# A change to a kernel

A Trainium2 kernel in raw Bass. Each change is traced through the code before it is run; then its result is given, and at the end why.

## The inputs

From the reference program:

~~~python
kernel_name = 'mk_vit_tower_d4_tok_img768_r4_cced93'
~~~

The reference program's inputs, by name, type and shape:

~~~text
x: float32 [4, 32, 128, 128]
L0_tok_conv_w: float32 [128, 32, 8, 8]
L0_tok_conv_b: float32 [128]
L0_tok_ln1_g: float32 [2, 128]
L0_tok_ln1_b: float32 [2, 128]
L0_tok_qkv_w: float32 [2, 128, 1536]
L0_tok_out_w: float32 [2, 512, 128]
L0_tok_out_b: float32 [2, 128]
L0_tok_ln2_g: float32 [2, 128]
L0_tok_ln2_b: float32 [2, 128]
L0_tok_ff1_w: float32 [2, 128, 512]
L0_tok_ff1_b: float32 [2, 512]
L0_tok_ff2_w: float32 [2, 512, 128]
L0_tok_ff2_b: float32 [2, 128]
L0_tok_lnf_g: float32 [128]
L0_tok_lnf_b: float32 [128]
L0_tok_head_w: float32 [128, 192]
L0_tok_head_b: float32 [192]
L0_attn_conv_w: float32 [12, 3, 16, 4]
L0_attn_conv_b: float32 [12, 3, 16]
L0_attn_mem_Wq: float32 [4, 16, 16]
L0_attn_mem_Wk: float32 [4, 16, 16]
L0_attn_mem_Wv: float32 [4, 128, 16]
L0_attn_mem_Wg_w: float32 [4, 1, 16]
L0_attn_mem_Wg_b: float32 [4, 1]
L0_attn_mem_Wout: float32 [4, 16, 128]
L0_attn_gate_w: float32 [384, 192]
L0_attn_router_w: float32 [12, 192]
L0_attn_router_b: float32 [12]
L0_attn_mixg_w: float32 [192, 192]
L0_attn_mixg_b: float32 [192]
L0_attn_mix_w: float32 [192, 192]
L0_attn_mix_b: float32 [192]
L0_ffn_w_fc: float32 [768, 192]
L0_ffn_b_fc: float32 [768]
L0_ffn_w_proj: float32 [192, 768]
L0_ffn_b_proj: float32 [192]
L0_ffn_alpha_e: float32 [3]
L0_ffn_alpha_r: float32 [3]
L1_attn_w_qkv: float32 [192, 576]
L1_attn_w_proj: float32 [192, 192]
L1_attn_b_proj: float32 [192]
L1_ffn_gate_w: float32 [8, 192]
L1_ffn_w1: float32 [8, 192, 768]
L1_ffn_b1: float32 [8, 768]
L1_ffn_w2: float32 [8, 768, 192]
L1_ffn_b2: float32 [8, 192]
L2_attn_w0: float32 [192, 512]
L2_attn_w1: float32 [512, 192]
L2_attn_w2: float32 [192, 512]
L2_ffn_ln_w: float32 [192]
L2_ffn_w_router: float32 [192, 16]
L2_ffn_wi: float32 [16, 192, 768]
L2_ffn_wo: float32 [16, 768, 192]
L3_attn_w_qkv: float32 [576, 192]
L3_attn_b_qkv: float32 [576]
L3_attn_w_out: float32 [192, 192]
L3_attn_b_out: float32 [192]
L3_ffn_ln_gamma: float32 [192]
L3_ffn_ln_beta: float32 [192]
L3_ffn_router_w: float32 [192, 8]
L3_ffn_w1: float32 [8, 192, 768]
L3_ffn_w2: float32 [8, 768, 192]
~~~

## The kernel

This version passes the check below. Parts that the changes do not touch are left out, as marked.

~~~python
from contextlib import ExitStack, contextmanager
import numpy as np
import concourse.bass as bass
from concourse import mybir
from concourse.alu_op_type import AluOpType as ALU
F32 = mybir.dt.float32
U32, I32 = mybir.dt.uint32, mybir.dt.int32
ACT = mybir.ActivationFunctionType
AX = mybir.AxisListType
P = 128
B, N = 4, 256
T = B * N
NT = T // P
TPB = N // P
D = 192
HF = D // 2
DT = 128
HD = 16
NH = 12
SLOT = 32
HG = 3
LM = 64
FF = 768
FT = FF // P
BLOCKS = (2 * T + 8 * (P - 1)) // P
assert BLOCKS >= (T + 16 * (P - 1)) // P
BANK = 512
NB = 8
class Steps:
    def __init__(self, eng, sem):
        self.eng, self.sem, self.n = eng, sem, 0
    def mark(self, ins):
        ins.then_inc(self.sem, 1)
        self.n += 1
        return self.n
    def then(self, ins):
        self.eng.wait_ge(self.sem, self.mark(ins))
class Jobs:
    def __init__(self, core, sems, order, banks=None):
        self.core, self.sems, self.order = core, sems, order
        self.banks = banks or list(range(NB))
        self.index = {key: k for k, (key, _) in enumerate(order)}
        assert len(self.index) == len(order)
    def bank(self, key):
        return self.core.bank[self.banks[self.index[key] % len(self.banks)]]
    def taken(self, key):
        k = self.index[key]
        who = self.order[k][1]
        count = sum(1 for _, w in self.order[:k + 1] if w == who)
        return (self.sems["vector_took"] if who == "v" else self.sems["scalar_took"]), count
    def bank_free(self, pe, key):
        k = self.index[key] - len(self.banks)
        if k >= 0:
            pe.wait_ge(*self.taken(self.order[k][0]))
    def ready(self, key):
# ... lines 56 to 71 stand in the diff
    def __init__(self, nc, ctx):
        self.nc, self.ctx = nc, ctx
        self.psum = ctx.enter_context(nc.psum_tensor("psum", [P, NB, BANK], F32))
        self.bank = [self.psum[:, i, :] for i in range(NB)]
        self.counter = 0
    def uid(self):
        self.counter += 1
        return self.counter
    def sb(self, name, shape, scope=None):
        return (scope or self.ctx).enter_context(self.nc.sbuf_tensor(name, shape, F32))
    def allocate(self):
        self.H = self.sb("residual", [P, NT, D])
        self.XN = self.sb("normed", [P, NT, D])
        self.XT = self.sb("normedT", [HF, 2, T])
        self.ident = self.sb("ident", [P, P])
        self.eps = self.sb("eps", [P, 2])
        self.eps5, self.eps6 = self.eps[:, 0:1], self.eps[:, 1:2]
        self.rows = self.sb("rows", [P, ROW_LEN])
        self.cols = self.sb("cols", [P, COL_LEN])
        self.ffn_b0 = self.sb("ffn_b0", [P, FT])
        self.ffn_b1 = self.sb("ffn_b1", [P, D])
        self.pick_top = self.sb("pick_top", [P, NT])
        self.rank = self.sb("rank", [P, 16])
        self.zero_row, self.full, self.tri = self.sb("zero_row", [P, D]), self.sb("full", [P, P]), self.sb("tri", [P, P])
        self.before = self.sb("before", [P, 16, 16])
        self.multiples = self.sb("multiples", [P, BLOCKS])
        self.rows_zeroed = self.ctx.enter_context(self.nc.semaphore("rows_zeroed"))
        names = ["scattered"] + [f"stored{n}" for n in range(4)] + [f"back{n}" for n in range(4)]
        self.soft = {n: self.ctx.enter_context(self.nc.semaphore(n)) for n in names}
        self.soft_at = {n: 0 for n in names}
        self.block_rows = self.nc.dram_tensor("block_rows", (BLOCKS * P, D), F32, kind="Internal").ap()
        self.block_outs = self.nc.dram_tensor("block_outs", (BLOCKS * P, D), F32, kind="Internal").ap()
        self.rows_in = self.ctx.enter_context(self.nc.semaphore("rows_in"))
        self.cols_in = self.ctx.enter_context(self.nc.semaphore("cols_in"))
        self.weights_in, self.tile = {}, {}
    def allocate_weights(self, names, scope):
        for name in names:
            self.tile[name] = self.sb(name, list(self.w[name].shape), scope)
            self.weights_in[name] = self.ctx.enter_context(self.nc.semaphore(name + "_in"))
    def load_weights(self, sp, names):
        for name in names:
            tile, src = self.tile[name], self.w[name]
            sp.dma_start(tile[tuple(slice(None) for _ in src.shape)], src).then_inc(self.weights_in[name], 16)
    def row(self, name):
        at, n = ROW_AT[name]
        return self.rows[:, at:at + n]
    def col(self, name):
        at, n = COL_AT[name]
        return self.cols[:, at:at + n]
def halves(width):
    return [(0, DT)] if width == DT else [(0, HF), (HF, HF)]
def norm_and_turn(c, X, XN, XT, width, eps, gain=None, shift=None, sync=None):
    nc = c.nc
    parts = halves(width)
    HT = NT // 2
    with ExitStack() as mem:
        stats = mem.enter_context(nc.sbuf_tensor(f"stats{c.uid()}", [P, NT, 6], F32))
        mv = mem.enter_context(nc.sbuf_tensor(f"mv{c.uid()}", [P, NT, 2], F32))
        rstd = mem.enter_context(nc.sbuf_tensor(f"rstd{c.uid()}", [P, 2, NT], F32))
        spare = mem.enter_context(nc.sbuf_tensor(f"spare{c.uid()}", [P, 1], F32))
        with stage(nc, JOB_SEMS + "stats_done moments_done std_ready row_normed") as (block, s):
# ... lines 133 to 137 left out
            def _(dve):
# ... lines 139 to 145 left out
                for g in range(2):
# ... lines 147 to 149 left out
                    for t in range(HT * g, HT * g + HT):
                        nc.vector.tensor_scalar(XN[:, t, 0:width], X[:, t, 0:width], mv[:, t, 0:1], rstd[:, 1, t:t + 1],
                                                ALU.subtract, ALU.mult).then_inc(s["row_normed"], 1)
                for g, p in jobs.by("v"):
                    n = parts[p][1]
                    dve.wait_ge(*jobs.ready((g, p)))
                    dst, src = XT[0:n, p, g * BANK:(g + 1) * BANK], jobs.bank((g, p))[0:n, :]
                    if gain is None:
# ... lines 158 to 162 left out
            def _(act):
                nc.scalar.activation(spare[:, :], c.eps5, ACT.Sqrt)
# ... lines 165 to 168 left out
                for g, p in jobs.by("s"):
                    n = parts[p][1]
                    act.wait_ge(*jobs.ready((g, p)))
                    dst, src = XT[0:n, p, g * BANK:(g + 1) * BANK], jobs.bank((g, p))[0:n, :]
                    if gain is None:
# ... lines 174 to 178 left out
            def _(pe):
                for g, p in [key for key, _ in order]:
                    lo, n = parts[p]
                    pe.wait_ge(s["row_normed"], HT * (g + 1))
                    for i in range(HT):
                        last = pe.transpose(jobs.bank((g, p))[0:n, i * P:(i + 1) * P],
                                            XN[:, HT * g + i, lo:lo + n], c.ident[:, :])
                    last.then_inc(s["product_ready"], 1)
def tokenizer_patches(c, w):
    nc = c.nc
    STEPS = 16
    with ExitStack() as mem:
# ... lines 191 to 237 left out
def tokenizer_attention(c, layer):
# ... lines 239 to 242 left out
    with ExitStack() as mem:
# ... lines 244 to 252 left out
        ctx = sb("ctxbd", [P, B, M4, P])
# ... lines 254 to 261 left out
        order += [(("ctx", b), "v") for b in range(B)]
# ... lines 263 to 267 left out
        with stage(nc, JOB_SEMS + "kmax_ready ctx_zero q_exped q_normed pool_step") as (block, s):
            jobs = Jobs(c, s, order)
            @block.gpsimd
            def _(pool):
                nc.gpsimd.memset(ctx[:, :, :, :], 0.0).then_inc(s["ctx_zero"], 1)
# ... lines 273 to 275 left out
            def _(pe):
# ... lines 277 to 279 left out
                for key, _ in order:
# ... lines 281 to 303 left out
                    elif kind == "ctx":
# ... lines 305 to 311 left out
                    elif kind == "att":
                        _, b, h = key
                        pe.wait_ge(*jobs.taken(("ctx", b)))
                        for i in range(2):
                            m = 2 * h + i
                            last = pe.matmul(bank[:, i * N:(i + 1) * N], ctx[:, b, m, :],
# ... lines 318 to 353 left out
            def _(dve):
# ... lines 355 to 388 left out
                for b in range(B):
                    dve.wait_ge(*jobs.ready(("ctx", b)))
                    for h in range(2):
                        r = slice(h * DH, (h + 1) * DH)
                        last = nc.vector.tensor_tensor(
                            ctx[r, b, :, r], jobs.bank(("ctx", b)).rearrange("p (m d) -> p m d", m=M4)[r, :, r],
# ... lines 395 to 409 left out
def tokenizer_ffn(c, layer):
# ... lines 411 to 413 left out
    with ExitStack() as mem:
        hid = mem.enter_context(nc.sbuf_tensor(f"tokhid{layer}", [P, M4, T], F32))
        order = [(("h", m, g), "s") for g in range(2) for m in range(M4)] + [(("out", g), "v") for g in range(2)]
        with stage(nc, JOB_SEMS) as (block, s):
# ... lines 418 to 437 left out
            def _(act):
                for key in jobs.by("s"):
                    _, m, g = key
                    act.wait_ge(*jobs.ready(key))
                    b = c.col(f"tok_ff1_b{layer}")[:, m:m + 1]
# ... lines 443 to 448 left out
def tokenizer_head(c):
    nc = c.nc
    order = [(("head", t), "v") for t in range(0, NT, 2)]
    with stage(nc, JOB_SEMS) as (block, s):
# ... lines 453 to 462 left out
        def _(dve):
            for key in jobs.by("v"):
                t = key[1]
                dve.wait_ge(*jobs.ready(key))
                nc.vector.tensor_tensor(c.H[:, t:t + 2, :], jobs.bank(key)[:, 0:2 * D].rearrange("p (t d) -> p t d", t=2),
                                        c.row("head_b").unsqueeze(1).to_broadcast([P, 2, D]),
                                        ALU.add).then_inc(s["vector_took"], 1)
def prepare(c):
    nc = c.nc
    with stage(nc, "ident_zero ident_ready tri_full before_full") as (block, s):
# ... lines 473 to 479 left out
        def _(dve):
            nc.vector.memset(c.eps5, 1e-5)
# ... lines 482 to 508 left out
def add_rows(c, dve, step, jobs, s, name, bias=None):
    nc = c.nc
    for t in range(0, NT, 2):
        dve.wait_ge(*jobs.ready((name, t)))
        h, p = c.H[:, t:t + 2, :], jobs.bank((name, t))[:, 0:2 * D].rearrange("p (t d) -> p t d", t=2)
        if bias is None:
# ... lines 515 to 518 left out
def gated_convolutions(c):
    nc = c.nc
    with ExitStack() as mem:
        def sb(name, shape):
            return mem.enter_context(nc.sbuf_tensor(name, shape, F32))
        gateT, valueT, headT = sb("gateT", [HF, 2, T]), sb("valueT", [HF, 2, T]), sb("headT", [HF, 2, T])
        memT = sb("memT", [MD, T])
        channels_out = nc.dram_tensor("gated_channels", (D, T), F32, kind="Internal").ap()
        channels_back = nc.dram_tensor("convolved_channels", (D, T), F32, kind="Internal").ap()
        convolve_and_remember(c, gateT, valueT, headT, memT, channels_out, channels_back)
        mix_channels(c, headT, memT, channels_back)
def convolve_and_remember(c, gateT, valueT, headT, memT, channels_out, channels_back):
# ... lines 531 to 533 left out
    with ExitStack() as mem:
# ... lines 535 to 562 left out
        with stage(nc, names) as (block, s):
# ... lines 564 to 586 left out
            def _(pe):
                for name in EARLY:
                    pe.wait_ge(c.weights_in[name], 16)
                for key, _ in order:
                    kind, bank = key[0], jobs.bank(key)
                    jobs.bank_free(pe, key)
                    if kind in ("gate", "value", "head"):
# ... lines 594 to 596 left out
                        for k in range(2):
                            last = pe.matmul(bank[0:HF, :], w[:, k, lo:lo + HF], c.XT[:, k, g * BANK:(g + 1) * BANK],
# ... lines 599 to 636 left out
            def _(act):
# ... lines 638 to 649 left out
                for m in range(2):
                    for g in range(2):
                        act.wait_ge(*jobs.ready(("head", m, g)))
                        nc.scalar.activation(headT[:, m, g * BANK:(g + 1) * BANK], jobs.bank(("head", m, g))[0:HF, :],
                                             ACT.Sigmoid, bias=c.col("router_b")[0:HF, m:m + 1]).then_inc(s["scalar_took"], 1)
# ... lines 655 to 708 left out
            def _(dve):
                step = Steps(dve, s["vector_step"])
                dve.wait_ge(c.cols_in, 16)
                taps = c.col("conv_taps").rearrange("p (q j k) -> p q j k", q=PAIRS, j=3)
                bias = c.col("conv_bias").rearrange("p (q j) -> p q j", q=PAIRS)
# ... lines 714 to 727 left out
                for j in range(3):
# ... lines 729 to 737 left out
                    for n in range(max(map(len, chains))):
                        for q in range(PAIRS):
# ... lines 740 to 744 left out
                            if k is None:
# ... lines 746 to 755 left out
def mix_channels(c, headT, memT, channels_back):
    nc = c.nc
    with ExitStack() as mem:
# ... lines 759 to 761 left out
        with stage(nc, JOB_SEMS + "channels_in weighted gated") as (block, s):
# ... lines 763 to 786 left out
            def _(act):
                for key in jobs.by("s"):
                    _, m, g = key
                    act.wait_ge(*jobs.ready(key))
                    nc.scalar.activation(gateT[:, m, g * BANK:(g + 1) * BANK], jobs.bank(key)[0:HF, :], ACT.Sigmoid,
                                         bias=c.col("mixg_b")[0:HF, m:m + 1]).then_inc(s["scalar_took"], 1)
# ... lines 793 to 807 left out
def mask_entangled_ffn(c, pool, step):
# ... lines 809 to 827 left out
    step.mark(nc.gpsimd.tensor_tensor(c.ffn_b0[:, :], c.col("ffn_b_fc"), c.coef_hid[:, :, 0], ALU.mult))
# ... lines 829 to 831 left out
def entangled_ffn(c):
    nc = c.nc
    with ExitStack() as mem:
        hid = mem.enter_context(nc.sbuf_tensor("ffn_hidden", [P, FT, T], F32))
        order = [(("h", m, g), "s") for g in range(2) for m in range(FT)] + [(("out", t), "v") for t in range(0, NT, 2)]
        with stage(nc, JOB_SEMS) as (block, s):
            jobs = Jobs(c, s, order)
            @block.tensor
            def _(pe):
                for key, _ in order:
                    bank = jobs.bank(key)
                    jobs.bank_free(pe, key)
                    if key[0] == "h":
                        _, m, g = key
                        for k in range(2):
                            last = pe.matmul(bank, c.tile["ffn_fcT"][:, k, m * P:(m + 1) * P], c.XT[:, k, g * BANK:(g + 1) * BANK],
                                             start=(k == 0), stop=(k == 1))
                    else:
                        pe.wait_ge(*jobs.taken(("h", FT - 1, key[1] // 4)))
                        for i in range(2):
                            t = key[1] + i
                            for m in range(FT):
                                last = pe.matmul(bank[:, i * D:(i + 1) * D], hid[:, m, t * P:(t + 1) * P],
                                                 c.tile["ffn_proj"][:, m, :], start=(m == 0), stop=(m == FT - 1))
                    last.then_inc(s["product_ready"], 1)
            @block.scalar
            def _(act):
                for key in jobs.by("s"):
                    _, m, g = key
                    act.wait_ge(*jobs.ready(key))
                    nc.scalar.activation(hid[:, m, g * BANK:(g + 1) * BANK], jobs.bank(key), ACT.Gelu_apprx_tanh,
                                         bias=c.ffn_b0[:, m:m + 1]).then_inc(s["scalar_took"], 1)
            @block.vector
            def _(dve):
                add_rows(c, dve, Steps(dve, s["vector_step"]), jobs, s, "out", c.ffn_b1[:, :])
# ... lines 867 to 870 left out
def nystrom_attention(c):
    nc = c.nc
    with ExitStack() as mem:
        def sb(name, shape):
            return mem.enter_context(nc.sbuf_tensor(name, shape, F32))
        c.Vtok = sb("nys_Vtok", [P, NT, D])
        c.k1T = sb("nys_k1T", [P, PAIRS, T])
        c.W = sb("nys_W", [P, COMBOS, HD])
        c.QL, c.KL = sb("nys_QL", [P, HG, B * LM]), sb("nys_KL", [P, HG, B * LM])
        with ExitStack() as early:
            c.QT, c.KTok = c.sb("nys_QT", [P, HG, T], early), c.sb("nys_KT_feat", [P, HG, T], early)
            nystrom_project(c)
            nystrom_token_kernels(c)
        c.KT, c.V, c.VT = (sb(n, [P, COMBOS, P]) for n in ("nys_KT", "nys_inv", "nys_invT"))
        nystrom_landmark_kernel(c)
        nystrom_invert(c)
        nystrom_apply(c)
def nystrom_project(c):
    nc = c.nc
    order = [(("qk", m, g), "s") for m in range(2 * HG) for g in range(2)] + [(("v", t), "v") for t in range(0, NT, 2)]
    with stage(nc, JOB_SEMS) as (block, s):
        jobs = Jobs(c, s, order)
        @block.tensor
        def _(pe):
            for key, _ in order:
                bank = jobs.bank(key)
                jobs.bank_free(pe, key)
                if key[0] == "qk":
                    _, m, g = key
                    for k in range(2):
                        last = pe.matmul(bank, c.tile["nys_qk"][:, k, m * P:(m + 1) * P], c.XT[:, k, g * BANK:(g + 1) * BANK],
                                         start=(k == 0), stop=(k == 1))
                else:
                    for i in range(2):
                        t = key[1] + i
                        for k in range(2):
                            last = pe.matmul(bank[:, i * D:(i + 1) * D], c.XT[:, k, t * P:(t + 1) * P], c.tile["nys_v"][:, k, :],
# ... lines 908 to 932 left out
def nystrom_landmark_kernel(c):
    nc = c.nc
    with ExitStack() as mem:
# ... lines 936 to 1023 left out
def nystrom_token_kernels(c):
    nc = c.nc
    with ExitStack() as mem:
# ... lines 1027 to 1159 left out
def nystrom_invert(c):
# ... lines 1161 to 1163 left out
    with ExitStack() as mem:
# ... lines 1165 to 1167 left out
        R = sb("inv_rest", [P, COMBOS, P])
# ... lines 1169 to 1238 left out
def nystrom_apply(c):
    nc = c.nc
    with ExitStack() as mem:
# ... lines 1242 to 1245 left out
        with stage(nc, JOB_SEMS + "z_zero") as (block, s):
# ... lines 1247 to 1288 left out
            def _(dve):
                step = Steps(dve, s["vector_step"])
                step.then(nc.vector.tensor_tensor(c.H[:, :, :], c.H[:, :, :], c.Vtok[:, :, :], ALU.add))
# ... lines 1292 to 1318 left out
def route_top2(c, router, gate, slots, block_expert, eps, b2=None):
# ... lines 1320 to 1322 left out
    with ExitStack() as mem:
# ... lines 1324 to 1332 left out
        if b2 is not None:
            order += [(("turn", g), "v") for g in range(2)] + [(("out", t), "v") for t in range(0, NT, 2)]
        with stage(nc, JOB_SEMS + "shifted exped picked gates_ready slots_ready") as (block, s):
            jobs = Jobs(c, s, order)
            @block.gpsimd
            def _(pool):
                for k in range(2):
                    scatter_rows(c, pool, c.XN, slots, k, (s["slots_ready"], k + 1))
            @block.tensor
            def _(pe):
                for name in ("moe1_gate", "moe1_b2"):
                    pe.wait_ge(c.weights_in[name], 16)
                for key, _ in order:
                    bank = jobs.bank(key)
                    if key[0] == "logits":
                        for t in range(NT):
                            for k in range(2):
                                last = pe.matmul(bank[:, t * E:(t + 1) * E], c.XT[:, k, t * P:(t + 1) * P], router[:, k, :],
# ... lines 1351 to 1370 left out
            def _(dve):
# ... lines 1372 to 1391 left out
                if b2 is not None:
# ... lines 1393 to 1402 left out
class Places:
# ... lines 1404 to 1417 left out
    def find(self, dve, step, jobs, picks, slots, block_expert):
# ... lines 1419 to 1424 left out
        nc.vector.tensor_tensor(counts[:, 0:NT, :], counts[:, 0:NT, :], both[:, 0], ALU.add
                                ).then_inc(jobs.sems["vector_took"], 1)
# ... lines 1427 to 1444 left out
        for k, one in enumerate(picks):
            step.then(nc.vector.tensor_tensor(self.where[:, :, :], counts[:, 0:NT, :], one[:, :, :], ALU.mult))
            step.then(nc.vector.tensor_reduce(self.slot[:, :], self.where[:, :, :], AX.X, ALU.add))
            nc.vector.tensor_copy(slots[:, k, :], self.slot[:, :]).then_inc(jobs.sems["slots_ready"], 1)
            dve.wait_ge(jobs.sems["slots_ready"], k + 1)
# ... lines 1450 to 1455 left out
def experts_in_blocks(c, name, slots, block_expert, K, E, func, b1, affine, finish):
# ... lines 1457 to 1464 left out
    LOADS1 = 16 * (1 if b1 is None else 2)
    turns = [(blk, k) for blk in range(BLOCKS) for k in range(2)]
    turns = [turns[i:i + 4] for i in range(0, len(turns), 4)]
    with ExitStack() as mem:
# ... lines 1469 to 1485 left out
        with stage(nc, "turned vector_took scalar_took hidden_ready hidden_taken outputs_ready outputs_taken "
# ... lines 1487 to 1499 left out
            def _(sp):
                def load(b, u, first=False):
# ... lines 1502 to 1505 left out
                    if b1 is not None:
# ... lines 1507 to 1558 left out
            def take_turned(eng, who, took):
                for n, turn in enumerate(turns):
                    if n % 2 == who:
# ... lines 1562 to 1565 left out
                        for k in range(2):
                            if affine is None:
                                last = (nc.vector.tensor_copy if who else nc.scalar.copy)(dst[:, k], src[:, k])
                            elif who:
                                last = nc.vector.tensor_scalar(dst[:, k], src[:, k], affine[0][0:HF, k:k + 1],
                                                               affine[1][0:HF, k:k + 1], ALU.mult, ALU.add)
                            else:
                                last = nc.scalar.activation(dst[:, k], src[:, k], ACT.Identity, bias=affine[1][0:HF, k:k + 1],
                                                            scale=affine[0][0:HF, k:k + 1])
                        last.then_inc(took, 1)
            @block.scalar
            def _(act):
# ... lines 1578 to 1581 left out
                def hidden(b, u):
                    for part, ms in enumerate(((0, 1, 2, 3), (4, 5))):
                        act.wait_ge(s["hidden_ready"], 2 * b + part + 1)
                        src = c.bank[2 * u + part]
                        if b1 is None:
# ... lines 1587 to 1615 left out
def top2_ffn(c, name, router, func, eps, b1=None, b2=None, affine=None):
    nc = c.nc
    with ExitStack() as mem:
        gate = [mem.enter_context(nc.sbuf_tensor(f"{name}_gate{k}", [P, NT], F32)) for k in range(2)]
        slots = mem.enter_context(nc.sbuf_tensor(name + "_slots", [P, 2, NT], U32))
        block_expert = mem.enter_context(nc.sbuf_tensor(name + "_block_expert", [P, BLOCKS], I32))
        route_top2(c, router, gate, slots, block_expert, eps, b2)
        def finish(dve, step, outs, arrived):
            for t in range(NT):
                dve.wait_ge(*arrived(t))
                for k in range(2):
                    step.then(nc.vector.scalar_tensor_tensor(c.H[:, t, :], outs[:, t, k, :], gate[k][:, t:t + 1],
                                                             c.H[:, t, :], ALU.mult, ALU.add))
        experts_in_blocks(c, name, slots, block_expert, 2, 8, func, b1, affine, finish)
# ... lines 1630 to 1632 left out
def test_time_training(c):
    nc = c.nc
    with ExitStack() as mem:
        def sb(name, shape):
            return mem.enter_context(nc.sbuf_tensor(name, shape, F32))
        U, S, V = sb("ttt_u", [P, B, TTT]), sb("ttt_s", [P, B, TTT]), sb("ttt_v", [P, B, TTT])
# ... lines 1639 to 1654 left out
        with stage(nc, JOB_SEMS + "u_copied hidden_ready g_ready") as (block, s):
            jobs = Jobs(c, s, order)
            tok = lambda b, chunk: slice((TPB * b + chunk) * P, (TPB * b + chunk + 1) * P)
            chunk1 = lambda k: c.XT[:, k, :].rearrange("p (b i n) -> p b i n", b=B, i=TPB)[:, :, 1, :]
            @block.tensor
            def _(pe):
                for name in ("ttt_w0", "ttt_w1", "ttt_w2", "ttt_w1T"):
                    pe.wait_ge(c.weights_in[name], 16)
                for key, _ in order:
                    kind, n, bank = key[0], key[1], jobs.bank(key)
                    jobs.bank_free(pe, key)
                    if kind in "uv":
                        w = c.tile["ttt_w0"] if kind == "u" else c.tile["ttt_w2"]
                        for k in range(2):
                            last = pe.matmul(bank, c.XT[:, k, tok(n, 0)], w[:, k, :], start=(k == 0), stop=(k == 1))
# ... lines 1670 to 1692 left out
                    elif kind in ("g0", "g2"):
                        src = DU if kind == "g0" else DV
                        pe.wait_ge(*jobs.taken(("da", B - 1)))
                        for b in range(B):
                            last = pe.matmul(bank[0:HF, :], c.XN[:, TPB * b, n * HF:(n + 1) * HF], src[:, b, :],
# ... lines 1698 to 1713 left out
            def _(act):
# ... lines 1715 to 1724 left out
                for m in range(TH):
                    act.wait_ge(*jobs.ready(("u1", m)))
                    nc.scalar.activation(gate[:, m, :], jobs.bank(("u1", m)), ACT.Silu).then_inc(s["scalar_took"], 1)
            @block.vector
            def _(dve):
# ... lines 1730 to 1743 left out
                for b in range(B):
                    dve.wait_ge(*jobs.ready(("o", b)))
                    o = jobs.bank(("o", b))[:, 0:D]
                    step.then(nc.vector.tensor_tensor(G[:, b, :], o, c.XN[:, TPB * b, :], ALU.subtract))
                    nc.vector.tensor_scalar(G[:, b, :], G[:, b, :], 2.0 / (B * P * D), None, ALU.mult).then_inc(s["g_ready"], 1)
                    nc.vector.tensor_tensor(c.H[:, TPB * b, :], c.H[:, TPB * b, :], o, ALU.add).then_inc(s["vector_took"], 1)
# ... lines 1750 to 1768 left out
                for b2 in range(2):
                    dve.wait_ge(*jobs.ready(("o1", b2)))
                    h = c.H.rearrange("p (b i) d -> p b i d", b=B)[:, 2 * b2:2 * b2 + 2, 1, :]
# ... lines 1772 to 1775 left out
def switch_ffn(c):
    nc = c.nc
    with ExitStack() as mem:
        def sb(name, shape):
            return mem.enter_context(nc.sbuf_tensor(name, shape, F32))
        NM = sb("sw_normed", [P, NT, D])
        best, drop, keep = sb("sw_best", [P, NT]), sb("sw_drop", [P, NT]), sb("sw_keep", [P, NT])
        slots = mem.enter_context(nc.sbuf_tensor("sw_slots", [P, 1, NT], U32))
        block_expert = mem.enter_context(nc.sbuf_tensor("sw_block_expert", [P, BLOCKS], I32))
        switch_route(c, NM, best, drop, keep, slots, block_expert)
        def finish(dve, step, outs, arrived):
            step.then(nc.vector.tensor_tensor(c.H[:, :, :], c.H[:, :, :], c.XN[:, :, :], ALU.add))
            for t in range(NT):
                step.then(nc.vector.scalar_tensor_tensor(c.H[:, t, :], NM[:, t, :], drop[:, t:t + 1], c.H[:, t, :],
                                                         ALU.mult, ALU.add))
            for t in range(NT):
                dve.wait_ge(*arrived(t))
                step.mark(nc.vector.scalar_tensor_tensor(c.H[:, t, :], outs[:, t, 0, :], keep[:, t:t + 1], c.H[:, t, :],
                                                         ALU.mult, ALU.add))
        experts_in_blocks(c, "switch", slots, block_expert, 1, SE, ACT.Relu, None, None, finish)
def switch_route(c, NM, best, drop, keep, slots, block_expert):
# ... lines 1797 to 1799 left out
    with ExitStack() as mem:
# ... lines 1801 to 1810 left out
        with stage(nc, JOB_SEMS + "squared rms_ready normed shifted exped chosen slots_ready") as (block, s):
# ... lines 1812 to 1816 left out
            def _(act):
                for t in range(NT):
                    if t >= 2:
                        act.wait_ge(s["squared"], t - 1)
                    nc.scalar.activation(square[:, t % 2, :], c.XN[:, t, :], ACT.Square,
# ... lines 1822 to 1824 left out
                for g in range(2):
                    act.wait_ge(*jobs.ready(("turn", g, 0)))
                    nc.scalar.copy(c.XT[:, 0, g * BANK:(g + 1) * BANK], jobs.bank(("turn", g, 0))[0:HF, :]
# ... lines 1828 to 1831 left out
            def _(pe):
                pe.wait_ge(c.weights_in["switch_router"], 16)
                for key, _ in order:
# ... lines 1835 to 1841 left out
                    elif kind == "logits":
                        for k in range(2):
                            pe.wait_ge(*jobs.taken(("turn", 1, k)))
                        for t in range(NT):
                            for k in range(2):
                                last = pe.matmul(bank[:, t * E:(t + 1) * E], c.XT[:, k, t * P:(t + 1) * P],
# ... lines 1848 to 1859 left out
            def _(dve):
# ... lines 1861 to 1863 left out
                for t in range(NT):
                    nc.vector.scalar_tensor_tensor(NM[:, t, :], c.XN[:, t, :], rms[:, t:t + 1], c.row("switch_ln_w"),
                                                   ALU.mult, ALU.mult).then_inc(s["normed"], 1)
                for g in range(2):
                    dve.wait_ge(*jobs.ready(("turn", g, 1)))
                    nc.vector.tensor_copy(c.XT[:, 1, g * BANK:(g + 1) * BANK], jobs.bank(("turn", g, 1))[0:HF, :]
# ... lines 1870 to 1889 left out
def softmax_attention(c):
    nc = c.nc
    with ExitStack() as mem:
        def sb(name, shape):
            return mem.enter_context(nc.sbuf_tensor(name, shape, F32))
        QT, KT, V = sb("att_QT", [P, HG, T]), sb("att_KT", [P, HG, T]), sb("att_V", [P, NT, D])
        AO = sb("att_rows", [P, NT, D])
        attention_project(c, QT, KT, V)
        attention_heads(c, QT, KT, V, AO)
        attention_out(c, AO)
def attention_project(c, QT, KT, V):
    nc = c.nc
    order = [(("qk", m, g), "s") for m in range(2 * HG) for g in range(2)] + [(("v", t), "v") for t in range(0, NT, 2)]
    with stage(nc, JOB_SEMS) as (block, s):
        jobs = Jobs(c, s, order)
        @block.tensor
        def _(pe):
            for name in ("att_qk", "att_v"):
                pe.wait_ge(c.weights_in[name], 16)
            for key, _ in order:
                bank = jobs.bank(key)
                jobs.bank_free(pe, key)
                if key[0] == "qk":
                    _, m, g = key
                    for k in range(2):
                        last = pe.matmul(bank, c.tile["att_qk"][:, k, m * P:(m + 1) * P], c.XT[:, k, g * BANK:(g + 1) * BANK],
                                         start=(k == 0), stop=(k == 1))
                else:
                    for i in range(2):
                        t = key[1] + i
                        for k in range(2):
                            last = pe.matmul(bank[:, i * D:(i + 1) * D], c.XT[:, k, t * P:(t + 1) * P], c.tile["att_v"][:, k, :],
# ... lines 1922 to 1924 left out
        def _(act):
            for key in jobs.by("s"):
# ... lines 1927 to 1929 left out
                nc.scalar.activation(dst[:, m % HG, g * BANK:(g + 1) * BANK], jobs.bank(key), ACT.Identity,
                                     bias=c.col("att_b_qk")[:, m:m + 1]).then_inc(s["scalar_took"], 1)
# ... lines 1932 to 1939 left out
def attention_heads(c, QT, KT, V, AO):
# ... lines 1941 to 1944 left out
    with ExitStack() as mem:
# ... lines 1946 to 2033 left out
                                                          AX.X, ALU.max, negate=True))
                        nc.vector.tensor_scalar(negmax[:, j, :], negmax[:, j, :], SCALE, None,
                                                ALU.mult).then_inc(s["max_ready"], 1)
                    elif who == "v" and key[0] == "t":
                        turned(nc.vector.tensor_copy, s["vector_took"], dve, key[1])
                    elif who == "v":
                        _, b, i, q = key
                        t = TPB * b + i
                        dve.wait_ge(*jobs.ready(key))
                        if q == 0:
                            dve.wait_ge(*jobs.taken(("s", 12 * b + 11)))
                            step.then(nc.vector.reciprocal(inv[:, t, :], sums[:, t, :]))
                        heads, at = slice(4 * q, 4 * q + 4), AT_WINDOW[q]
                        nc.vector.tensor_tensor(AO[:, t, :].rearrange("p (h d) -> p h d", h=NH)[:, heads],
                                                jobs.bank(key).rearrange("p (h x) -> p h x", h=4)[:, :, at:at + HD],
                                                inv[:, t, heads].unsqueeze(2).to_broadcast([P, 4, HD]),
                                                ALU.mult).then_inc(s["vector_took"], 1)
def attention_out(c, AO):
    nc = c.nc
    with ExitStack() as mem:
        AOT = mem.enter_context(nc.sbuf_tensor("att_rowsT", [HF, 2, T], F32))
        order = [(("turn", g, k), "sv"[k]) for g in range(2) for k in range(2)] + [(("out", t), "v") for t in range(0, NT, 2)]
        with stage(nc, JOB_SEMS) as (block, s):
            jobs = Jobs(c, s, order)
            @block.tensor
            def _(pe):
                pe.wait_ge(c.weights_in["att_out"], 16)
                for key, _ in order:
                    bank = jobs.bank(key)
                    jobs.bank_free(pe, key)
                    if key[0] == "turn":
                        _, g, k = key
                        for i in range(4):
                            last = pe.transpose(bank[0:HF, i * P:(i + 1) * P], AO[:, 4 * g + i, k * HF:(k + 1) * HF],
                                                c.ident[:, :])
                    else:
                        for k in range(2):
                            pe.wait_ge(*jobs.taken(("turn", key[1] // 4, k)))
                        for i in range(2):
                            t = key[1] + i
                            for k in range(2):
                                last = pe.matmul(bank[:, i * D:(i + 1) * D], AOT[:, k, t * P:(t + 1) * P], c.tile["att_out"][:, k, :],
                                                 start=(k == 0), stop=(k == 1))
                    last.then_inc(s["product_ready"], 1)
            @block.scalar
            def _(act):
                for _, g, k in jobs.by("s"):
                    act.wait_ge(*jobs.ready(("turn", g, 0)))
                    nc.scalar.copy(AOT[:, 0, g * BANK:(g + 1) * BANK], jobs.bank(("turn", g, 0))[0:HF, :]
                                   ).then_inc(s["scalar_took"], 1)
            @block.vector
            def _(dve):
                for g in range(2):
                    dve.wait_ge(*jobs.ready(("turn", g, 1)))
                    nc.vector.tensor_copy(AOT[:, 1, g * BANK:(g + 1) * BANK], jobs.bank(("turn", g, 1))[0:HF, :]
                                          ).then_inc(s["vector_took"], 1)
                add_rows(c, dve, Steps(dve, s["vector_step"]), jobs, s, "out", c.row("att_b_out"))
def keep_rows(c):
    with stage(c.nc, "") as (block, s):
        @block.vector
        def _(dve):
            c.nc.vector.tensor_tensor(c.H[:, :, :], c.H[:, :, :], c.XN[:, :, :], ALU.add)
def first_layers(c):
    norm_and_turn(c, c.H, c.XN, c.XT, D, c.eps5)
    gated_convolutions(c)
    norm_and_turn(c, c.H, c.XN, c.XT, D, c.eps5)
    entangled_ffn(c)
    norm_and_turn(c, c.H, c.XN, c.XT, D, c.eps5)
    nystrom_attention(c)
def later_layers(c):
    c.allocate_weights(LATE, c.ctx)
    def load_late(sp):
        c.load_weights(sp, LATE)
        sp.dma_start(blocks_of(c.block_rows), c.zero_row[:, :].unsqueeze(1).to_broadcast([P, BLOCKS, D])).then_inc(
            c.rows_zeroed, 16)
    norm_and_turn(c, c.H, c.XN, c.XT, D, c.eps5, sync=load_late)
    top2_ffn(c, "moe1", c.tile["moe1_gate"], ACT.Gelu, 1e-9, c.w["moe1_b1"], c.tile["moe1_b2"])
    norm_and_turn(c, c.H, c.XN, c.XT, D, c.eps5)
    test_time_training(c)
    norm_and_turn(c, c.H, c.XN, c.XT, D, c.eps5)
    switch_ffn(c)
    norm_and_turn(c, c.H, c.XN, c.XT, D, c.eps5)
    softmax_attention(c)
    norm_and_turn(c, c.H, c.XN, c.XT, D, c.eps5)
    keep_rows(c)
    norm_and_turn(c, c.XN, c.XN, c.XT, D, c.eps5, c.col("moe3_gamma"), c.col("moe3_beta"))
    top2_ffn(c, "moe3", c.tile["moe3_router"], ACT.Silu, 0.0,
             affine=(c.col("moe3_gamma"), c.col("moe3_beta")))
ROWS = [("conv_b", DT), ("tok_out_b0", DT), ("tok_out_b1", DT), ("tok_ff2_b0", DT), ("tok_ff2_b1", DT),
        ("head_b", D), ("mix_b", D), ("ffn_b_proj", D), ("nys_b_proj", D), ("att_b_v", D), ("att_b_out", D),
        ("switch_ln_w", D), ("alpha", 6), ("mem_Wg_b", 4)]
COLS = [("tok_ln1_g0", 1), ("tok_ln1_b0", 1), ("tok_ln1_g1", 1), ("tok_ln1_b1", 1),
        ("tok_ln2_g0", 1), ("tok_ln2_b0", 1), ("tok_ln2_g1", 1), ("tok_ln2_b1", 1), ("lnf_g", 1), ("lnf_b", 1),
        ("tok_ff1_b0", 4), ("tok_ff1_b1", 4), ("router_b", 2), ("mixg_b", 2), ("ffn_b_fc", 6),
        ("conv_taps", 6 * 3 * 4), ("conv_bias", 6 * 3), ("att_b_qk", 2 * HG),
        ("moe3_gamma", 2), ("moe3_beta", 2)]
def spans(table):
    at, out = 0, {}
    for name, width in table:
        out[name] = (at, width)
        at += width
    return out, at
ROW_AT, ROW_LEN = spans(ROWS)
COL_AT, COL_LEN = spans(COLS)
TOK = ("tok_qkv", "tok_out", "tok_ff1", "tok_ff2", "head_w")
EARLY = ("gate_wT", "router_wT", "mixg_wT", "mix_wT", "mem_qk", "ffn_fcT", "ffn_proj", "nys_qk", "nys_v", "nys_proj")
LATE = ("ttt_w0", "ttt_w2", "ttt_w1", "ttt_w1T", "att_qk", "att_v", "att_out", "moe1_b2", "moe1_gate", "switch_router",
        "moe3_router")
def tokenizer(c, scope):
    c.X = c.sb("tok_residual", [P, NT, DT], scope)
    c.YT = c.sb("tok_rowsT", [P, 1, T], scope)
    tokenizer_patches(c, c.w)
    for layer in range(2):
        norm_and_turn(c, c.X, c.XN, c.YT, DT, c.eps5, c.col(f"tok_ln1_g{layer}"), c.col(f"tok_ln1_b{layer}"))
        tokenizer_attention(c, layer)
        norm_and_turn(c, c.X, c.XN, c.YT, DT, c.eps5, c.col(f"tok_ln2_g{layer}"), c.col(f"tok_ln2_b{layer}"))
        tokenizer_ffn(c, layer)
# ... lines 2151 to 2156 stand in the diff
        out_done = ctx.enter_context(nc.semaphore("out_done"))
        c.allocate()
        prepare(c)
        with ExitStack() as early:
            c.allocate_weights(EARLY, early)
            with ExitStack() as tok:
                c.allocate_weights(TOK, tok)
                tokenizer(c, tok)
            first_layers(c)
        later_layers(c)
        with stage(nc, "") as (block, s):
            @block.sync
# ... lines 2169 to 2174 stand in the diff
    o["patches"] = f(a["x"].reshape(B, 32, 16, 2, 4, 16, 8).transpose(1, 4, 3, 6, 0, 2, 5).reshape(P, 16, T))
    o["conv_w"] = f(a["L0_tok_conv_w"].reshape(P, 32, 2, 4, 8).transpose(1, 3, 2, 4, 0).reshape(P, 16, P))
    o["tok_qkv"] = f(a["L0_tok_qkv_w"].transpose(1, 0, 2))
    o["tok_out"] = f(a["L0_tok_out_w"].reshape(2, 4, P, DT).transpose(2, 0, 1, 3))
    o["tok_ff1"] = f(a["L0_tok_ff1_w"].transpose(1, 0, 2))
    o["tok_ff2"] = f(a["L0_tok_ff2_w"].reshape(2, 4, P, DT).transpose(2, 0, 1, 3))
    o["head_w"] = a["L0_tok_head_w"]
    def split(m):
        return f(m.reshape(2, HF, -1).transpose(1, 0, 2))
    def tiles(m, p=P):
        return f(m.reshape(-1, p, m.shape[-1]).transpose(1, 0, 2))
    def pad_heads(m):
        z = np.zeros((m.shape[0], NH, SLOT), m.dtype)
        z[:, :, :HD] = m.reshape(m.shape[0], NH, HD)
        return z.reshape(m.shape[0], NH * SLOT)
    o["gate_wT"] = split(a["L0_attn_gate_w"].T)
    o["router_wT"] = split(np.repeat(a["L0_attn_router_w"], HD, axis=0).T)
    o["mixg_wT"] = split(a["L0_attn_mixg_w"].T)
    o["mix_wT"] = split(a["L0_attn_mix_w"].T)
    m = np.zeros((64, 64 + 64 + 4), np.float32)
    for h in range(4):
        r = slice(16 * h, 16 * h + 16)
        m[r, 16 * h:16 * h + 16] = a["L0_attn_mem_Wq"][h].T
        m[r, 64 + 16 * h:64 + 16 * h + 16] = a["L0_attn_mem_Wk"][h].T
        m[r, 128 + h] = a["L0_attn_mem_Wg_w"][h, 0]
    o["mem_qk"] = m
    o["mem_v"] = f(a["L0_attn_mem_Wv"].transpose(1, 0, 2).reshape(P, 64))
    o["mem_out"] = f(a["L0_attn_mem_Wout"].transpose(2, 0, 1).reshape(P, 64))
    o["ffn_fcT"] = split(a["L0_ffn_w_fc"].T)
    o["ffn_proj"] = tiles(f(a["L0_ffn_w_proj"].T))
    q, k, v = (a["L1_attn_w_qkv"][:, i * D:(i + 1) * D] for i in range(3))
    o["nys_qk"] = split(np.concatenate([pad_heads(q), pad_heads(k)], 1))
    o["nys_v"] = split(v)
    o["nys_proj"] = split(a["L1_attn_w_proj"])
    o["moe1_w1"] = f(a["L1_ffn_w1"].reshape(8, 2, HF, FF).transpose(0, 2, 1, 3))
    o["moe1_w2"] = f(a["L1_ffn_w2"].reshape(8, FT, P, D).transpose(0, 2, 1, 3))
    o["moe1_b1"] = f(a["L1_ffn_b1"].reshape(8, FT, P).transpose(0, 2, 1))
    o["moe1_b2"] = a["L1_ffn_b2"]
    o["moe1_gate"] = split(a["L1_ffn_gate_w"].T)
    o["ttt_w0"], o["ttt_w2"] = split(a["L2_attn_w0"]), split(a["L2_attn_w2"])
    o["ttt_w1"], o["ttt_w1T"] = tiles(a["L2_attn_w1"]), split(f(a["L2_attn_w1"].T))
    o["switch_router"] = split(a["L2_ffn_w_router"])
    o["switch_w1"] = f(a["L2_ffn_wi"].reshape(16, 2, HF, FF).transpose(0, 2, 1, 3))
    o["switch_w2"] = f(a["L2_ffn_wo"].reshape(16, FT, P, D).transpose(0, 2, 1, 3))
    wq, wk, wv = (a["L3_attn_w_qkv"][i * D:(i + 1) * D].T for i in range(3))
    o["att_qk"] = split(np.concatenate([pad_heads(wq), pad_heads(wk)], 1))
    o["att_v"], o["att_out"] = split(f(wv)), split(f(a["L3_attn_w_out"].T))
    o["moe3_router"] = split(a["L3_ffn_router_w"])
    o["moe3_w1"] = f(a["L3_ffn_w1"].reshape(8, 2, HF, FF).transpose(0, 2, 1, 3))
    o["moe3_w2"] = f(a["L3_ffn_w2"].reshape(8, FT, P, D).transpose(0, 2, 1, 3))
    bqkv = a["L3_attn_b_qkv"]
    rows = {"conv_b": a["L0_tok_conv_b"], "head_b": a["L0_tok_head_b"], "mix_b": a["L0_attn_mix_b"],
            "ffn_b_proj": a["L0_ffn_b_proj"], "nys_b_proj": a["L1_attn_b_proj"], "att_b_v": bqkv[2 * D:],
            "att_b_out": a["L3_attn_b_out"], "switch_ln_w": a["L2_ffn_ln_w"],
            "alpha": np.concatenate([a["L0_ffn_alpha_e"], a["L0_ffn_alpha_r"]]), "mem_Wg_b": a["L0_attn_mem_Wg_b"][:, 0]}
    for i in range(2):
        rows[f"tok_out_b{i}"], rows[f"tok_ff2_b{i}"] = a["L0_tok_out_b"][i], a["L0_tok_ff2_b"][i]
    o["rows"] = np.concatenate([rows[n] for n, _ in ROWS])[None]
    cols = np.zeros((P, COL_LEN), np.float32)
    def col(name, m):
        at, n = COL_AT[name]
        m = m.reshape(n, -1)
        cols[:m.shape[1], at:at + n] = m.T
    for i in range(2):
        for n in ("ln1_g", "ln1_b", "ln2_g", "ln2_b"):
            col(f"tok_{n}{i}", a[f"L0_tok_{n}"][i])
        col(f"tok_ff1_b{i}", a["L0_tok_ff1_b"][i])
    col("lnf_g", a["L0_tok_lnf_g"])
    col("lnf_b", a["L0_tok_lnf_b"])
    col("router_b", np.repeat(a["L0_attn_router_b"], HD))
    col("mixg_b", a["L0_attn_mixg_b"])
    col("ffn_b_fc", a["L0_ffn_b_fc"])
    cw = a["L0_attn_conv_w"].reshape(6, 2, 3, HD, 4)
    taps = np.broadcast_to(cw[:, :, None], (6, 2, B, 3, HD, 4)).transpose(1, 2, 4, 0, 3, 5).reshape(P, 72)
    cb = a["L0_attn_conv_b"].reshape(6, 2, 3, HD)
    bias = np.broadcast_to(cb[:, :, None], (6, 2, B, 3, HD)).transpose(1, 2, 4, 0, 3).reshape(P, 18)
    cols[:, COL_AT["conv_taps"][0]:][:, :72] = taps
    cols[:, COL_AT["conv_bias"][0]:][:, :18] = bias
    bq, bk = pad_heads(bqkv[None, :D])[0], pad_heads(bqkv[None, D:2 * D])[0]
    col("att_b_qk", np.concatenate([bq, bk]))
    col("moe3_gamma", a["L3_ffn_ln_gamma"])
    col("moe3_beta", a["L3_ffn_ln_beta"])
    o["cols"] = cols
    return {k: f(v) for k, v in o.items()}
def kernel(**inputs):
    import concourse.bacc as _bacc
    from concourse.bass_utils import run_bass_kernel_spmd as _run
    nc = _bacc.Bacc("TRN2", target_bir_lowering=False, num_devices=1)
    arrays = _layouts({k: np.asarray(v) for k, v in inputs.items()})
    w = {}
    for name, a in arrays.items():
        w[name] = nc.dram_tensor(name + "_dram", a.shape, mybir.dt.from_np(a.dtype), kind="ExternalInput").ap()
    out = nc.dram_tensor("out_0_dram", (B, N, D), F32, kind="ExternalOutput").ap()
    tower(nc, w, out)
    r = _run(nc, [{name + "_dram": a for name, a in arrays.items()}], core_ids=[0])
    return r.results[0]["out_0_dram"]
~~~

## The check

Each version is built for the chip and then run in the instruction-level simulator with its race detector on. The run must end, and the outputs must be finite and agree with the reference within bounds. A version can fail by a data race, a semaphore race, a deadlock, NaN or inf, wrong values, a read of memory that it has not written, or a refusal by the build. The simulator fills memory that was never written with NaN and refuses most reads of bytes that still belong to an earlier tile. The race detector takes semaphore waits and drains, with what follows from them, as order. Queue order serves between TensorE's matmuls and transposes, except in the row-tile case below; on another engine it does not order a compute instruction's write after an earlier compute instruction's read, whatever the distance. It also counts as data races, when nothing orders them, two engines on one PSUM bank and 32-partition quadrant, reads included; two matmuls from different row tiles of one tiling mode into one bank and quadrant; and two Pool instructions in which different Q7 cores both read or both write the same 16 partitions, the cores being counted from each operand's start partition. A wait on an engine's compute instruction covers its earlier compute instructions. Most reads of SBUF or PSUM bytes last written under another tensor's name are refused, padding included.

## Change 1, to the kernel above

~~~diff
--- before.py
+++ after.py
@@ -56,16 +56,19 @@
         return self.sems["product_ready"], self.index[key] + 1
     def by(self, who):
         return [key for key, w in self.order if w == who]
+class Used:
+    scope, sems = None, []
 @contextmanager
 def stage(nc, names):
-    with ExitStack() as ctx:
-        made = {n: ctx.enter_context(nc.semaphore(n + f"_{nc.get_next_instruction_name()}")) for n in names.split()}
-        with nc.Block(no_gpsimd_drain=True) as block:
-            yield block, made
-        nc.gpsimd.drain()
-        for n in names.split():
-            nc.gpsimd.sem_clear(made[n])
-        nc.all_engine_barrier()
+    scope = ExitStack()
+    made = {n: scope.enter_context(nc.semaphore(n + f"_{nc.get_next_instruction_name()}")) for n in names.split()}
+    for sem in Used.sems:
+        nc.gpsimd.sem_clear(sem)
+    with nc.Block() as block:
+        yield block, made
+    if Used.scope is not None:
+        Used.scope.close()
+    Used.scope, Used.sems = scope, [made[n] for n in names.split()]
 JOB_SEMS = "product_ready vector_took scalar_took vector_step scalar_step "
 PATCH_SEMS = " ".join(f"patch{k}" for k in range(16))
 class Core:
@@ -2151,6 +2154,7 @@
     norm_and_turn(c, c.X, c.XN, c.YT, DT, c.eps5, c.col("lnf_g"), c.col("lnf_b"))
     tokenizer_head(c)
 def tower(nc, w, out):
+    Used.scope, Used.sems = None, []
     with ExitStack() as ctx:
         c = Core(nc, ctx)
         c.w, c.stack = w, ctx
@@ -2169,6 +2173,7 @@
             def _(sp):
                 sp.dma_start(out.rearrange("b (t p) d -> p (b t) d", p=P), c.H[:, :, :]).then_inc(out_done, 16)
                 sp.wait_ge(out_done, 16)
+        Used.scope.close()
 def _layouts(a):
     f = np.ascontiguousarray
     o = {}
~~~

### Trace

1. The diff, hunk by hunk.
 - `Used` is added, holding one scope and one list of semaphores.
 - `stage` no longer closes its semaphores on its own exit. It opens `scope`, allocates the names, has Pool clear `Used.sems` (the preceding stage's set), runs `nc.Block()` without `no_gpsimd_drain=True`, then closes the preceding scope and stores its own. The trailing `nc.gpsimd.drain()`, the clears of its own set and `nc.all_engine_barrier()` are gone.
 - `tower` resets `Used` at its start.
 - `tower` closes `Used.scope` after the last stage.
 - No SBUF tile, PSUM bank, shape or index is altered.

2. First trips. Name the semaphore sets S1, S2, S3.
 - Stage 1 is `prepare`. `Used.sems` is empty, so nothing is cleared. S1 has four names: `ident_zero ident_ready tri_full before_full`. After the block `Used.scope` is None, nothing is closed, and S1 is stored.
 - Stage 2 (patches): S2 is allocated while S1 is still held, so the numbers are disjoint. Pool clears S1, block 2 runs on S2, S1 is freed, and S2 is stored.
 - Stage 3 (the first `norm_and_turn`): S3 may take S1's numbers. Pool clears S2, and block 3 runs on S3.
 So a number is used in stage k, cleared before block k+1, freed after block k+1, and used again in stage k+2 at the earliest.

3. Can the clear of S1 meet a wait or increment of stage 1 still pending? The old code issued `sem_clear(made[n])` right after the block, with only a Pool drain between. The last increments of many stages have no waiter: in `keep_rows` there is no increment at all, and in `attention_out` the last `vector_took` from `add_rows` is not waited on by another engine in the printed lines. For the old Pool clear to be ordered after such increments and after PE's and ACT's last waits, the block's exit had to join the engines with their work finished, Pool's own excepted. The new clear also stands after that exit, in Pool's stream, so it has the same order against DVE, ACT, PE and SP.

4. What of Pool's own work, now that the explicit `nc.gpsimd.drain()` is gone? The flag `no_gpsimd_drain=True` went with it, so by its name the block's exit now drains Pool itself. Pool's memset with `.then_inc(s["ctx_zero"], 1)` in `tokenizer_attention` is finished before the exit join, and before the clear at the next stage's head. A drain waits for the engine to go fully idle, as the Trainium skill's PSUM page states, so the increment on the memset has fired. The exchange is even.

5. Can an increment of stage 3 on a reused number come before Pool's clear of S1? The clear is in Pool's stream ahead of block 2. PE, ACT, DVE and SP may enter block 2 before Pool has cleared, yet they touch only S2 there. They reach block 3 through the exit of block 2, where Pool also joins, after its clears and its drain. Thus clear(S1) → exit of block 2 → first use in block 3. The removed `all_engine_barrier()` gave this order inside one stage, and the intervening block exit now gives it one stage later.

6. A middle trip: stage k is `norm_and_turn`, stage k+1 is `entangled_ffn`. Both want `product_ready` and start counting at 1. S(k) ends with `product_ready` at 4 after its four turns (g 0 to 1, p 0 to 1). `entangled_ffn` creates its own `product_ready` on another number, zeroed before the previous block's exit, so `jobs.ready(("h",0,0))` waits for 1 on a fresh counter. The stale 4 sits on the held number and nobody in `entangled_ffn` waits on it. Counts are right.

7. Semaphores allocated between stages: `allocate_weights(LATE, c.ctx)` makes 11 after the last first-layer stage. At that moment S(last) is dirty but held, and the set before it is free and cleared ahead of the last exit. A LATE semaphore may land on one of the cleared numbers. Its first increment comes from the SP DMA in `load_late`, inside or after the next stage's start, past that exit. No stale value arises from the changed code. The scopes `tok` and `early` free their weight tiles just as before.

8. Does anything use SBUF or PSUM across the removed barrier? `mem` scopes close after `stage`, and the next tile in those bytes may be written by any engine after the block exit. Take `keep_rows`: DVE adds into `c.H`, with no semaphore, and the next `norm_and_turn` reads `c.XN` and writes it. By step 3 the exit already finishes DVE's work, and by step 4 Pool's too. Pool `memset(ctx[...])` and similar tiles are likewise settled. Neither form of the exit changes the waits on the DMAs' own semaphores.

9. Is there room? Lasting semaphores: `rows_zeroed`, nine soft ones, `rows_in`, `cols_in`, `out_done`: 13. EARLY adds 10, TOK 5, LATE 11. The patches stage may hold 16 plus the five of JOB_SEMS and some more, and its neighbours hold 4 or about 9. Two sets together are some tens, against the 256 that the Trainium skill's overview gives. Names carry `get_next_instruction_name()`, so two live `product_ready` differ.

10. Scopes now close out of last-in-first-out order: S1 closes while S2 lives. Could the allocator object? Each scope contains semaphores only, and no SBUF allocation is inside it. Whether semaphore numbers must be released in stack order is not printed and the Trainium skill does not say; the printed lines show no such demand.

11. The last trip: the output stage has names "". Its head clears the last expert stage's set, its block waits `out_done` at 16, its exit frees that set, and `Used.scope.close()` closes an empty scope. No stage semaphore is left dirty, and none is closed twice.

12. Weighing: the riskiest new access is the Pool clear that may run beside the other engines' entry to the next block. It closes by the order of lines in `stage`: the new set is made while the old one is held, and the release comes only after the next block's exit. The residue of doubt lies in the allocator's release order and the block's default exit. The forecast is that the version passes.

Verdict before the run: it passes the check (chance of passing: 85 in 100).

### Result

The version passed the check.

## Why change 1 passed

A near version failed with a data race:

~~~text
RaceCondition: Single-core race (core 0)
READ(ident) without proper synchronization with prior op WRITE(ident) which is Pool instruction #15, but this READ is only synchronized with Pool instructions through #12.
Prior Instruction I-79 :  PL TensorScalarAffineSelect out=[dt.float32@ident_set:[[128, 128], [1, 128]]] in=[R[Pool_val_1065353216_80], dt.float32@ident_set:[[128, 128], [1, 128]]] base=0 pattern=[[-1, 128]] channel_multiplier=1 compare_op=AluOpType.not_equal fill_value=nan  update:S[ident_ready_I-50]++1
[cut]
~~~

From that version to this one (the hunks that bear on the fault; 5 others are left out):

~~~diff
--- before.py
+++ after.py
@@ -63,8 +63,7 @@
     scope = ExitStack()
     made = {n: scope.enter_context(nc.semaphore(n + f"_{nc.get_next_instruction_name()}")) for n in names.split()}
-    nc.gpsimd.drain()
     for sem in Used.sems:
         nc.gpsimd.sem_clear(sem)
-    with nc.Block(no_gpsimd_drain=True) as block:
+    with nc.Block() as block:
         yield block, made
     if Used.scope is not None:
~~~

The place most likely to break is Pool's own unfinished work at the end of a stage. The old `stage` let the block end with `no_gpsimd_drain=True`, then ran `nc.gpsimd.drain()` and, after the clears, `nc.all_engine_barrier()`. The drain finished Pool's writes and the barrier passed that order to the other engines. Change 1 removes both, and `with nc.Block() as block:` takes their place: the block's exit itself now drains Pool before the engines go on.

The near version shows what that line prevents. It ran `nc.gpsimd.drain()` at the head of the next stage and still used `nc.Block(no_gpsimd_drain=True)`. That drain held back Pool alone; no barrier followed it before the other engines entered the next block. The message fits: the write of `ident` is Pool instruction #15, and the READ was synchronized with Pool only through #12. The cut message does not name the reader; it is likely a TensorE transpose using `c.ident`. The rule, from the check's text and the message, is that a read must be ordered after the Pool write by a wait or a drain and what follows from it.

Semaphore reuse holds too. A set is cleared before the next block and freed only after that block's exit, so its numbers return two stages later at the earliest.

The trace in hindsight. Step 4 decided it: the explicit Pool drain leaves, but the flag that suppressed the block's own drain leaves with it. Step 5 supplies the order for the clears. Step 4 read the default exit's drain from the flag's name, and step 3 inferred the exit's join; both bodies are unprinted. Step 9 estimated the patches stage, whose names are left out. Step 12 called the clears the riskiest access, while the near run shows that Pool's unfinished data writes were the closer danger; step 8 had covered these by way of step 4. The pass settles, for the simulator only, the open doubt on the default exit; the build, which went through, settles the one on the out-of-order release of scopes in step 10. No chip run is shown.

To carry over. When a drain and an all-engine barrier at the end of a stage are removed or moved, check that each engine's last writes, Pool's above all, are drained before the point where the other engines join, since a drain after the join orders only its own engine.
